# A change to a kernel

A Trainium2 kernel in raw Bass. Each change is traced through the code before it is run; then its result is given, and at the end why.

## The inputs

From the reference program:

~~~python
kernel_name = 'mk_decoder_preln_d2_seqx_r4_0f6842'
~~~

The reference program's inputs, by name, type and shape:

~~~text
x: float32 [32, 256, 256]
ctx_1024: float32 [32, 256, 256]
_lenS2: int32 [32]
L0_attn_wq: float32 [256, 256]
L0_attn_wk_a: float32 [64, 256]
L0_attn_wk_b: float32 [256, 64]
L0_attn_wv_a: float32 [64, 256]
L0_attn_wv_b: float32 [256, 64]
L0_attn_wo: float32 [256, 256]
L0_xattn_Wq: float32 [1024, 256]
L0_xattn_bq: float32 [1024]
L0_xattn_Wk: float32 [1024, 256]
L0_xattn_bk: float32 [1024]
L0_xattn_Wv: float32 [1024, 256]
L0_xattn_bv: float32 [1024]
L0_xattn_Wo: float32 [256, 1024]
L0_xattn_bo: float32 [256]
L0_ffn_w_router: float32 [256]
L0_ffn_W1: float32 [256, 1024]
L0_ffn_b1: float32 [1024]
L0_ffn_W2: float32 [1024, 256]
L0_ffn_b2: float32 [256]
L1_attn_Wq: float32 [256, 256]
L1_attn_bq: float32 [256]
L1_attn_Wk: float32 [256, 256]
L1_attn_bk: float32 [256]
L1_attn_Wv: float32 [256, 256]
L1_attn_bv: float32 [256]
L1_attn_Wo: float32 [256, 256]
L1_attn_bo: float32 [256]
L1_xattn_Wq: float32 [256, 256]
L1_xattn_Wk: float32 [256, 256]
L1_xattn_Wv: float32 [256, 256]
L1_xattn_Wo: float32 [256, 256]
L1_ffn_weight: float32 [256, 256]
L1_ffn_alpha: float32 [1]
L1_ffn_bias: float32 [256]
~~~

## The kernel

This version passes the check below. Parts that the changes do not touch are left out, as marked.

~~~python
import numpy as np
import concourse.bass as bass
from concourse import mybir
from contextlib import ExitStack
F32 = mybir.dt.float32
BF16 = mybir.dt.bfloat16
I32 = mybir.dt.int32
ALU = mybir.AluOpType
ACT = mybir.ActivationFunctionType
AX = mybir.AxisListType
P = 128
B, S, D = 32, 256, 256
H, HD = 16, 16
XD = 64
FF = 1024
NT = S // P
ND = D // P
HT = P // HD
PAIRS = H // 2
KEEP = int(S * (1.0 - 0.9))
CAP = S // 2
NJ, NU = 16, 16
QUADS = NJ // 2
EPS = 1e-5
BIG = 2.0 ** 64
FAR = 2.0 ** 100
NEG = -(2.0 ** 68)
ROUNDS = (KEEP + 7) // 8
assert KEEP % 8 == 1 and ROUNDS == 4
WEIGHTS = {
    "wq0": [P, ND, D], "wq0s": [P, ND, D], "wlat": [P, ND, P], "wkb": [P, D], "wkbs": [P, D],
    "ropec": [P, D], "ropes": [P, D], "ident": [P, P], "wvb": [P, D], "wo0": [P, ND, D], "hmask": [P, 2], "sel": [P, QUADS, P],
    "xwq": [P, ND, H * XD], "xwk": [P, ND, H * XD], "xwv": [P, ND, H * XD], "xwo": [P, 8, D],
    "xb": [XD, 3, H], "xbo": [P, D], "wrt": [P, ND, P], "w1": [P, ND, FF], "b1": [P, FF // P],
    "w2": [P, FF // P, D], "b2": [1, D],
    "swq": [P, ND, D], "swk": [P, ND, D], "swv": [P, ND, D], "swo": [P, ND, D],
    "sbq": [P, ND], "sbk": [P, ND], "sbv": [P, D], "sbo": [P, D],
    "cwq": [P, ND, D], "cwk": [P, ND, D], "cwv": [P, ND, D], "cwo": [P, ND, D],
    "wt": [P, ND, D], "alpha": [P, 1], "fbias": [P, D],
    "lower": [P, NT, S], "iota": [P, S], "groupq": [8, NJ * H * NU], "groupk": [8, NJ * H * NU],
    "keyid": [P, NT],
}
FIRST = list(WEIGHTS)[:12]
def runs(text):
    return "".join(t[0] * int(t[1:] or 1) for t in text.split())
ORDER_START = {
    "pe": runs("m21 s m99"), "act": runs("m99"), "dve": runs("m20 s m99"), "pool": runs("m99"),
}
ORDER_FIRST = {
    "pe": runs("""
        h4 m h4 m h2 m h m h m h2 m h2 m2 h2 m2 h m3 h m h m h3 m2 h3 m2 h2 m h m h3 m2 h2 m h3 m3 h t m h m h m h m h m2 h13 m h5 t h t h t
        h t m h2 t m h2 m h m h m t h2 m t h t h t h m2 h t2 h t2 h m t h m t h t2 h m h2 m t h4 t2 m t h2 m h m t h3 t m2 t h t m h m t m h
        m2 t h m t h t m h m2 t h t m t m2 t m t h m t h m t h t h2 t h9 t h"""),
    "act": runs("""
        m h12 m h3 m h m h2 m h m h17 t h2 m h5 m2 h5 m h m h5 m h m h5 m2 h6 m2 h6 m2 h m h m h m2 h m h m h m h12 t h2 t5 h t2 h4 m t2 m
        t2 h4 m2 h m t h m h3 t4 h2 t h3 t h t3 h3 t h t h2 t2 h t3 h2 t2 h3 t4 h3 t h t h4 t h t h t h5 t h t4 h2 t h3 m t h t2 m h5 t2 h
        t2 m2 t h5 t m2 h m t3 h m t m t3 h m t m h m t m2 h t h t3 m t m t3 m2 t3 m t4 h m t h3 t h4 t"""),
    "dve": runs("""
        h t h2 m h m13 h m5 h m h14 m3 h4 m h11 t m h t h t h m3 t12 m t m t2 m t2 m t3 h m2 t m t4 h2 m t3 h t h m t m t h m2 h t3 h t h m
        t m3 t h t3 h t h t4 h3 t2 h t18 h3 m2 h m h7 t3 h2 t m h t"""),
    "pool": runs("""
        h m h3 m3 h8 m h t h2 t h2 t h t h m2 t15 h t3 h t h t5 h t m t2 h t3 h2 t3 h t15 h4 t"""),
}
ORDER_LAST = {
    "pe": runs("""
        h2 t h c2 t h t h t h t h c h t h c h3 c t c2 h t c h t h t h m h t h c2 h t c2 t2 c h c2 t h2 c2 t c t c t c2 t c2 h2 t c t c2 t c
        h2 c2 t c m h c h2 m2 t c h t h2 t m c m h c h2 t m2 h t m t h m t m h m c m h t h2 m h2 m t m2 t m2 t m2 h m h m t m t h t h2 m t
        m2 h3 t h t h4 m h2 m2 h c h t m t m h t m t c2 t h3 c h2 t c h3 t2 h2 t h2 c t h t h t c h t c3 t h c t h t2 h2 c t c h4 c2 t h t c
        t c h c t c2 h t2 h2 t h c2 t h3 t c2 t c h t h c h t h c2 h c t h t h c t c t h t h t c2 h c t h2 t h8 c h c t c t c t c t c h t c2
        t3 c t2 c t2 c t2 c t c t c t2 c2 t c5 t c t2 c3 t c2 t c t2 c t c2 t4 c3 t3 c t5 c15 t c18"""),
    "act": runs("""
        h c h3 c t c h t4 m t2 h2 t2 h2 t2 h4 c t2 h3 c h t h t h t3 h t h t h2 t h t2 h4 t3 h2 t h t h3 t3 c h4 c t2 c2 t2 c t c t h4 t c3
        t3 h c t c t c t2 c2 t h t h3 c2 h t c t h c t c h4 t h t c m t2 m h m h2 t h3 t h t m2 h2 c t h3 t h t4 h3 t h2 t h t h c t2 h2 t3
        h m h t m2 t m t m t2 m2 t m t m h t m h m h t2 m h m2 h t h m t h m4 h t h c h t5 m c h t h2 t2 c h t c h t h3 t h t h2 t h t h t2
        h t h2 t h2 t3 h4 t2 h t3 h2 t h2 t3 h4 t2 h2 t h t h t2 h4 t3 h c t h5 t2 c h c t h5 t c t c t2 c2 h t c2 h t4 h2 t h2 c t h c t h3
        t2 h2 t2 h c2 t2 c h3 t h2 t c h c t2 h t h t c2 t h t c t h t h t3 c t4 h t h c h2 t h c h c h t c3 t9 h t22 c t4 c2 t2 c2 t3 c t2
        c3 t2 c t c2 t c2 t c t2 c t4 c2 t2 c t3 c t12 c t6 c t4 c2 t c17 t c7"""),
    "dve": runs("""
        t h2 c3 t m t c2 t h2 m t9 m c2 t c2 t5 c t2 c2 t c t c3 h c5 t3 h t2 h t4 h t3 h t6 h t4 h t h t h m c3 t3 h t3 c3 h2 c t2 m h t m
        c h c t m5 h m h t m4 t m4 t7 h3 t2 h t h8 t4 c h2 c t c t h t2 m3 t c m h2 t2 h t11 c t c2 t7 c2 t c t c2 h t c2 t c3 t h c h c2 t2
        h2 t3 h t3 h3 t6 h t h t5 h t2 h t2 h t2 h t h t7 c t c t c t2 h4 c4 h3 t h2 t h2 t c t2 h c3 h c2 h t3 c4 t c2 t2 c t2 c t8 h t c2
        t5 c t c2 t4 c2 t c t24 c3 t3 c t c t c t2 c t4 c t4 c t5 c5 t c24"""),
    "pool": runs("""
        c2 t c h t2 h2 t h m t12 c m t3 m h t11 h t4 h t3 h c3 h t4 h t h2 t m t5 h t h t c t2 h t2 c2 h t h t h t12 h t6 h c t3 h t3 h t3 h
        t6 h t3 h t3 h t h t8 h3 c5 t c t20 c t12 h t9 c2 t c t8 c t2 c7"""),
}
ORDER = {
    "pe": runs("""
        h3 c t c t h c t c t c h c2 t c h t h2 c h c h t h c h c h t h t c t c h2 c h c t c h c2 h t c t c t h c2 m h t h c2 h c h c2 h2 t c
        h t c t c h3 c t m h2 t h t2 c h2 m c m2 t h m2 t h2 m t m2 t h2 m h m t h m h m t m t m t m4 t m3 c h t m h t m3 t m2 h m h t m h t
        m t m h4 t h4 t h c t h3 c t h t c t c2 t m c h2 c2 h t h2 c2 h t h2 c h t h c t h c t h c2 h t c h t c h c2 t c h t c2 h2 c2 t h2
        c3 t h2 c t h c t h2 c t h c h2 t h m t c t c h2 m2 t m h m2 h2 t m t m h2 m t m h2 m2 t h t m t m t m2 t m3 h m3 t m t h m3 t m h
        m2 h t m h t m t m h4 t h4 t h c h t h2 c t h c t c t c h c2 t c h t h c h2 c h t h c h c h t h t c t c h2 c h c t c h c h c t c t c
        t h c2 h t h c2 h c2 h c m h2 t c h t c t c h2 c t m h3 t h t2 c h2 m c m2 t h m2 t h m h t m h t m h m h m h t m h m t m t m t m5 t
        c m2 h t m h t m3 t m h m2 h t m h t m t m h4 t h4 t h c h3 c t2 h t c t c2 m t c2 h2 c h2 t h c2 h t h2 c h t h c t h c t h c h c t
        c h t c h c2 t c h c t c h2 c2 t h c3 t h3 c t h c t h c h t h c h2 t h m t c t c h2 m2 t m h m2 h2 m t m h t h m t m h2 m2 t h t m
        t m t m2 t m4 h m2 t m t h m3 t m h m2 h t m h t m t m h5 c h t h2 t h t h"""),
    "act": runs("""
        h2 c h t c h c h t h c t2 h t2 c h t5 h t h2 t h3 m t h2 t2 h t h2 t h t h2 t c2 h2 c t2 h2 t c2 h t h t2 c h2 t c2 t h2 t h2 c t c2
        h t h3 t c3 h4 t c h t h2 c t h3 c t c h t c h2 t h3 t h t c t h4 t h t3 h m t h2 t h3 t c h t h t h3 m4 t4 h2 t2 h t h t h t h2 t4
        m t m t m2 t m2 t m t c m2 t4 m2 t h m3 h t3 m2 t m2 h t h t m t h t m h t h2 c h c t h t h t c t3 h t3 c h t h t h7 t3 h2 t2 h3 t2
        h t h2 c t h2 t c2 h t h c2 t h2 t c t c t m t h2 t c h4 t c3 h4 t2 c3 h2 t h2 c t3 h t c h5 c2 h t c h t h4 t3 h c h5 t4 h t h m h
        t h c h3 t m t2 h m h m t m t h3 t2 h t2 h3 t3 h2 t5 m t m t m t2 m4 t2 m2 t2 m2 t h m3 t h t2 m2 t m h m t h m t2 h t m h t h c h2
        t h c h2 c t h t c t4 h c h t4 h t h2 t h3 t h t h3 t m t h t h t h2 t c2 h t h t h2 c t c2 t h t c h t h2 t c2 t h2 t h2 c t c t c
        h4 t c3 h4 t2 c h c h2 t h3 c t c h t c h t h4 t c h t2 h4 t h t3 h m t h2 t h3 t c t h2 t h2 m4 t3 h t h2 t h t h t h t h t h t4 m
        t m2 t c m2 t m2 t2 m2 t4 m2 h t m3 h t3 m2 t m2 t h2 t m t h t m h t h2 t h c h2 t h c t c t2 h t2 c h t3 h t h6 t3 h t h4 t3 h t h
        c t h3 c2 t h t h c2 t h2 t3 c m c t h2 t c h4 t c3 h4 t c t c2 h2 t h2 c t4 c h6 c2 h t c h t h4 t h t2 c h5 t4 h t h m t c h4 t h
        t2 m h2 m2 t m t h t h3 t h t2 h2 t h t h t6 m t m t2 m t m4 t2 m2 t2 m2 t h m3 h t3 m h m t m t m h m t2 h t m h t h2 t c"""),
    "dve": runs("""
        c2 t h c h t c t2 c h2 t c4 m c2 t4 c t c t2 c2 t c3 t c3 t2 m t8 m t2 h t3 h2 t h t h t h t4 h2 t c3 m h t h t h t c t c h c t c t2
        h2 t4 c t2 m2 h m2 h m2 t m4 t m3 t m2 t m t4 h t2 h2 t2 h t5 h t2 c h6 m h2 m2 t2 m t2 h3 c t c t2 c h c t2 h c3 m c t c2 t2 c3 t c
        t4 c6 t13 m h t2 h2 m t h2 t4 h2 t3 h m h t c3 t h t2 c h c h c t c h t4 c h t3 h t m3 t m2 h m3 t m4 t m2 t m t2 m t3 h t h2 t2 h
        t7 h t h6 m2 h m t m h t3 h c2 t h c t2 h2 c t c h t c3 m c3 t c t3 c t2 c t c t c3 t c3 t7 m t3 h m t5 h2 t h t2 h2 t3 h t h t c3 h
        m t h t h c t c t h c t c h t2 h t4 c t h2 m2 t m4 t m4 t m5 t m t6 h t h2 t3 h t5 h t h6 c m3 t h m t3 c h2 c2 h t2 h t c h t h t
        c3 m c t c2 t2 c2 t c t c t3 c6 t12 h m t2 h2 t m t h t2 h t2 h2 t3 h m h t c3 t h2 t2 c2 h c t c t2 h t2 h t c t2 h t m4 t m4 h t
        m4 t m t2 m3 t3 h t2 h t h t h t7 h t h6 m3 h t3 m h t h2 t c"""),
    "pool": runs("""
        c2 t h t2 c h2 t h t6 c t2 m t9 h2 t m t2 m h t h t3 h c t c t2 c t2 h t2 h t h t4 m t3 h c h t3 m t6 h2 t c2 t3 h2 t3 h t3 c t6 h
        t5 m t h t h m t3 h t2 h c2 t h c t7 h2 t4 m t3 h2 t2 c t h t6 c t2 h t m t h c h t3 h t3 c t9 h t3 h m h t3 m t2 h t c t c t h t2 h
        c t4 h2 t2 m t2 c t3 h2 m t9 h c2 t2 h t h t h t6 c t2 h t7 h t2 m t h t3 m h t h t2 c3 t2 h t4 h2 t h t5 m t3 h2 t3 h t5 c h t2"""),
}
LAPS = 4
FILL = {"t": ["00020100", "02010111", "00020101", "02010011"],
        "h": ["20111000100", "00211000000", "00121000100", "01111100000"],
        "c": ["00", "12", "21", "12"],
        "m": ["110", "010", "110", "010"]}
FILL_FIRST = {"t": ["02221000"],
        "h": ["21122000220", "22221000002"],
        "m": ["020", "100"]}
FILL_LAST = {"t": ["22200100", "22201000", "22222222"],
        "h": ["12000121000", "22222011000"],
        "c": ["10", "00", "12", "12"],
        "m": ["000"]}
COUNTS = dict(crs_ex=16, crs_k=1, crs_kT=1, crs_m3=1, crs_m3p=1, crs_nm=16, crs_on=2, crs_onT=1, crs_ont=1, crs_ot=2, crs_ott=1, crs_pv=8, crs_q=1,
              crs_qT=2, crs_rd=2, crs_s=16, crs_sp=4, crs_st=16, crs_v=1, crs_va=1, crs_x=1, crs_y=1, ctxA_in=16, ctxB_in=16, dveC=1,
              dveH=2, dveT=240, hm_ev=48, hm_ex=32, hm_nm=8, hm_o=8, hm_ot=8, hm_pn=8, hm_proj=12, hm_pt=8, hm_rr=8, hm_s=8, hm_tr=8,
              hm_vev=4, hm_vtr=4, hm_x2=1, hm_xb=1, hm_y=1, latT=1, lat_ps=1, len_in=16, lin_o=1, lin_xb=1, lin_y=1, ln0_rstd=1, ln0_stat=5,
              ln0_tr=1, ln0_xT=1, ln0_xn=2, ln1_rstd=1, ln1_stat=5, ln1_tr=1, ln1_xT=1, ln1_xn=2, ln2_rstd=1, ln2_stat=5, ln2_tr=1,
              ln2_xT=1, ln2_xn=2, ln3_rstd=1, ln3_stat=5, ln3_tr=1, ln3_xT=1, ln3_xn=2, ln4_rstd=1, ln4_stat=5, ln4_tr=1, ln4_xT=1,
              ln4_xn=2, ln5_rstd=1, ln5_stat=5, ln5_tr=1, ln5_xT=1, ln5_xn=2, mask_row=2, md_e=8, md_gate=1, md_h=2, md_hid=8, md_pickT=1,
              md_ptr=1, md_sel=1, md_selT=1, md_sps=1, md_srow=1, md_u=1, md_x3=2, md_xh=1, md_y=1, md_yff=1, mla_ex=16, mla_k=1, mla_kT=1,
              mla_m3=1, mla_m3p=1, mla_nm=16, mla_on=2, mla_onT=1, mla_ont=1, mla_ot=2, mla_ott=1, mla_pv=8, mla_q=1, mla_qT=2, mla_rd=2,
              mla_s=16, mla_sp=4, mla_st=16, mla_v=1, mla_va=1, mla_x=1, mla_y=1, sp_mul=16, sp_nm=16, sp_sc=16, sp_tk=16, sp_top=16,
              sp_xb=1, spa_ex=32, spa_k=1, spa_kT=2, spa_nm=16, spa_on=2, spa_onT=1, spa_ont=1, spa_ot=8, spa_ott=1, spa_pt=16, spa_pv=8,
              spa_q=1, spa_qT=4, spa_rd=2, spa_s=16, spa_tr=16, spa_v=1, spa_va=1, spa_x=1, spa_y=1, stored=16, x_in=16)
def program(nc, x_in, ctx_in, lens_in, w_in, out):
    es = ExitStack()
    with es:
        def sb(name, shape, dt=F32):
            return es.enter_context(nc.sbuf_tensor(name, shape, dt))
        def sem(name):
            return es.enter_context(nc.semaphore(name))
        skip = ("groupq", "groupk", "wt", "wq0s", "wkbs", "ropec", "ropes", "sel")
        w = {n: sb(n, shape) for n, shape in WEIGHTS.items() if n not in skip}
        weff = sb("weff", [P, ND, D])
        ones = sb("ones", [P, P])
        mask_lhs = sb("mask_lhs", [P, P], BF16)
        ident_b = sb("ident_b", [P, P], BF16)
        sel_b = sb("sel_b", [P, QUADS, P], BF16)
        sbq2 = sb("sbq2", [P, 2, ND])
        half_neg = sb("half_neg", [P, NT])
        bq8 = sb("bq8", [XD, H])
        tern = sb("tern", [P, 4])
        def banks(name, n):
            return [es.enter_context(nc.psum_tensor(f"{name}{i}", [P, 512], F32)) for i in range(n)]
        bankT, bankM, bankH = banks("bankT", 2), banks("bankM", 4), banks("bankH", 2)
        def norm_buffers(p):
            return dict(st=sb(p + "_st", [P, NT, 6]), mv=sb(p + "_mv", [P, NT, 2]), rs=sb(p + "_rs", [P, NT]),
                        xn=sb(p + "_xn", [P, NT, D]), xT=sb(p + "_xT", [P, ND, S]))
        xin = sb("xin", [P, NT, D])
        xa = sb("xa", [P, NT, D])
        x3b = sb("x3b", [P, NT, D])
        x4 = sb("x4", [P, NT, D])
        ctxA = sb("ctxA", [P, ND, S])
        ctxB = sb("ctxB", [P, ND, S])
        lnH, lnT, lnM = norm_buffers("lnH"), norm_buffers("lnT"), norm_buffers("lnM")
        def attention_buffers(p, ln):
            return dict(kT=sb(p + "kT", [P, ND, S]), q2=sb(p + "q2", [P, ND, 2, S]), va=sb(p + "va", [P, NT, H, 2 * HD]),
                        ot=sb(p + "ot", [P, 4, S]), on=ln["xn"], onT=ln["xT"], rd=sb(p + "rd", [P, 2, NT, HT]))
        bufM = attention_buffers("m_", lnM)
        bufM.update(nm=sb("m_nm", [P, NT, QUADS, 2]), res=sb("m_res", [P, NT, QUADS, 2]),
                    sp=sb("m_sp", [P, NT, 2, 32], BF16), m3=sb("m_m3", [P, 2 * S], BF16),
                    pT=[sb(f"m_pT{k}", [P, 2, 2 * S]) for k in range(2)])
        lnF = dict(st=sb("lnF_st", [P, NT, 6]), mv=sb("lnF_mv", [P, NT, 2]), rs=sb("lnF_rs", [P, NT]),
                   xn=bufM["pT"][0][:, 0, :].rearrange("p (t d) -> p t d", t=NT), xT=bufM["pT"][0][:, 1, :].rearrange("p (d s) -> p d s", d=ND))
        latT = lnF["xn"][:, 0, :]
        bufT = attention_buffers("t_", lnT)
        bufT.update(nm=sb("t_nm", [P, H, NT]), pr=sb("t_pr", [P, 2, NT, S]), pt=sb("t_pt", [P, 2, NT, S]))
        sc = sb("sc", [P, 3, NT, S])
        wk = sb("wk", [P, 2, NT, S])
        m8 = sb("m8", [P, 2, ROUNDS - 1, NT, 8])
        m8_last = sb("m8_last", [P, 2, NT, 16])
        mx0 = sb("mx0", [P, H, NT])
        taken = sp_ = bufT["pr"]
        xq_area = sb("xq_area", [P, NJ * H * NU])
        xk_area = sb("xk_area", [P, NJ * H * NU])
        xqT = xq_area[0:XD + 8, :].rearrange("p (g h u) -> p g (h u)", g=2 * NJ, h=H)
# ... lines 198 to 238 left out
        class Signals(dict):
            def __missing__(self, name):
                self[name] = sem(name)
                return self[name]
        g = Signals()
        with nc.Block() as block:
            @block.sync
            def _(sp):
                for n in FIRST:
                    sp.dma_start(w[n][:], w_in[n]).then_inc(s_w, 16)
                sp.dma_start(xin[:], x_in[0]).then_inc(g["x_in"], 16)
            @block.vector
            def _(dve):
# ... lines 252 to 255 left out
                nc.vector.memset(half_neg[:], -0.5).then_inc(s_set, 1)
                nc.vector.memset(m8_last[:], -BIG).then_inc(s_set, 1)
                nc.vector.memset(bufM["va"][:], 1.0).then_inc(s_set, 1)
                nc.vector.memset(bufT["va"][:], 1.0).then_inc(s_set, 1)
                dve.wait_ge(s_w, 16 * len(FIRST))
                for wt, ws, wide in ((w["wq0"], w["wq0s"], True), (w["wkb"], w["wkbs"], False)):
                    cos, sin = w["ropec"][:], w["ropes"][:]
                    if wide:
                        cos, sin = (a.unsqueeze(1).broadcast_to([P, ND, D]) for a in (cos, sin))
                    nc.vector.tensor_tensor(wt[:], wt[:], cos, ALU.mult).then_inc(s_rope, 1)
                    nc.vector.tensor_tensor(ws[:], ws[:], sin, ALU.mult).then_inc(s_rope, 1)
                dve.wait_ge(s_rope, 4)
                nc.vector.tensor_tensor(w["wq0"][:], w["wq0"][:], w["wq0s"][:], ALU.add).then_inc(s_rope, 1)
                nc.vector.tensor_tensor(w["wkb"][:], w["wkb"][:], w["wkbs"][:], ALU.add).then_inc(s_rope, 1)
                nc.vector.tensor_copy(ident_b[:], w["ident"][:]).then_inc(s_set, 1)
                nc.vector.tensor_copy(sel_b[:], w["sel"][:]).then_inc(s_set, 1)
                dve.wait_ge(s_set, 2)
                for r in range(0, P, 32):
                    one = nc.vector.memset(mask_lhs[r:r + 1, :], 1.0)
                one.then_inc(s_set, 1)
                dve.wait_ge(s_rope, 6)
                dve.wait_ge(s_set, 11)
        n0 = 11
        def load_others(sp):
            for n in others:
                sp.dma_start(w[n][:], w_in[n]).then_inc(s_w2, 16)
            sp.dma_start(xq_area[XD:XD + 8, :], w_in["groupq"]).then_inc(s_group, 16)
            sp.dma_start(xk_area[XD:XD + 8, :], w_in["groupk"]).then_inc(s_group, 16)
            sp.wait_ge(s_w2, 16 * len(others))
            sp.wait_ge(s_group, 32)
        def setup_pe(pe):
            pe.wait_ge(s_set, n0 + 1)
            nc.tensor.matmul(bankH[0][:, 0:1], ones[:], tern[:, 0:1], start=True, stop=True).then_inc(s_sum, 1)
            yield
        def setup_dve(dve):
            dve.wait_ge(s_w2, 16 * len(others))
            nc.vector.tensor_reduce(tern[:, 0:1], w["wt"][:], AX.XY, ALU.add,
                                    apply_absolute_value=True).then_inc(s_set, 1)
            nc.vector.tensor_scalar(bq8[:], w["xb"][:, 0, :], XD ** -0.5, None, ALU.mult).then_inc(s_set, 1)
            for j in range(2):
                nc.vector.tensor_scalar(sbq2[:, j, :], w["sbq"][:], w["hmask"][:, j:j + 1], None, ALU.mult).then_inc(s_set, 1)
            dve.wait_ge(s_sum, 1)
            nc.vector.tensor_scalar(tern[:, 1:2], bankH[0][:, 0:1], 1.0 / (D * D), 0.7, ALU.mult, ALU.mult).then_inc(s_set, 1)
            nc.vector.tensor_scalar(tern[:, 2:3], bankH[0][:, 0:1], 1.0 / (D * D), -0.7, ALU.mult, ALU.mult).then_inc(s_set, 1)
            dve.wait_ge(s_set, n0 + 6)
            nc.vector.tensor_scalar(weff[:], w["wt"][:], tern[:, 1:2], w["alpha"][:, 0:1], ALU.is_gt, ALU.mult).then_inc(s_set, 1)
            nc.vector.tensor_scalar(tern2[:], w["wt"][:], tern[:, 2:3], w["alpha"][:, 0:1], ALU.is_lt, ALU.mult).then_inc(s_set, 1)
            dve.wait_ge(s_set, n0 + 8)
            nc.vector.tensor_tensor(weff[:], weff[:], tern2[:], ALU.subtract).then_inc(s_set, 1)
            dve.wait_ge(s_set, n0 + 9)
            yield
        lap = {"n": 0}
        first, last = {}, {}
        def name_of(s):
            return next(n for n, x in g.items() if x is s)
        def owner(name):
            for letter, begins in (("c", ("crs_", "ln4_", "ln5_", "lin_", "len_in", "mask_row", "ctxB_in", "stored", "dveC")),
                                   ("m", ("mla_", "lat", "ln0_", "x_in", "ctxA_in")), ("h", ("hm_", "md_", "ln1_", "ln2_", "dveH")),
                                   ("t", ("sp_", "spa_", "ln3_", "dveT"))):
                if name.startswith(begins):
                    return letter
        def here(letter):
            return letter in first and first[letter] <= lap["n"] <= last[letter]
        def at(s, v):
            name = name_of(s)
            return s, v + (lap["n"] - first[owner(name)]) * COUNTS[name]
        def past(eng, *names):
            for n in names:
                o = owner(n)
                before = min(lap["n"], last[o] + 1) - first[o] if o in first else 0
                if before > 0:
                    eng.wait_ge(g[n], before * COUNTS[n])
        def fill(letter, place, to):
            table = {"loop": FILL, "first": FILL_FIRST, "last": FILL_LAST}.get(lap["of"], {})
            if letter in table:
                for _ in range(int(table[letter][lap["n"] - first[letter]][place])):
                    nc.tensor.matmul(to, w["xwq"][:, 0, 0:P], w["xwq"][:, 1, 0:P], start=True, stop=True)
        def ln_dve(dve, k, x, ln):
            for t in range(NT):
                nc.vector.bn_stats(ln["st"][:, t, :], x[:, t, :]).then_inc(g[f"ln{k}_stat"], 1)
            yield
            dve.wait_ge(*at(g[f"ln{k}_stat"], 2))
            for t in range(NT):
                nc.vector.bn_aggr(ln["mv"][:, t, :], ln["st"][:, t, :]).then_inc(g[f"ln{k}_stat"], 1)
        def ln_pool(pool, k, ln):
            yield
            pool.wait_ge(*at(g[f"ln{k}_stat"], 4))
            nc.gpsimd.tensor_scalar(ln["rs"][:], ln["mv"][:, :, 1], EPS, 1.0, ALU.add, ALU.mult).then_inc(g[f"ln{k}_stat"], 1)
            yield
            pool.wait_ge(*at(g[f"ln{k}_stat"], 5))
            nc.gpsimd.tensor_tensor(ln["rs"][:], ln["rs"][:], half_neg[:], ALU.pow).then_inc(g[f"ln{k}_rstd"], 1)
        def ln_dve2(dve, k, x, ln):
            dve.wait_ge(*at(g[f"ln{k}_rstd"], 1))
            for t in range(NT):
                nc.vector.tensor_scalar(ln["xn"][:, t, :], x[:, t, :], ln["mv"][:, t, 0:1], ln["rs"][:, t:t + 1],
                                        ALU.subtract, ALU.mult).then_inc(g[f"ln{k}_xn"], 1)
        def ln_pe(pe, k, ln, bank, free=None):
            yield
            pe.wait_ge(*at(g[f"ln{k}_xn"], 2))
            if free is not None:
                pe.wait_ge(*at(free, 1))
            for d in range(ND):
                for t in range(NT):
                    last = nc.tensor.transpose(bank[:, d * S + t * P:d * S + (t + 1) * P],
                                               ln["xn"][:, t, d * P:(d + 1) * P], w["ident"][:])
            last.then_inc(g[f"ln{k}_tr"], 1)
        def ln_act(act, k, ln, bank):
            yield
            act.wait_ge(*at(g[f"ln{k}_tr"], 1))
            nc.scalar.activation(ln["xT"][:].rearrange("p d s -> p (d s)"), bank[:], ACT.Copy).then_inc(g[f"ln{k}_xT"], 1)
        def project_T(bank, wt, xT, done):
            for e in range(ND):
                for d in range(ND):
                    last = nc.tensor.matmul(bank[:, e * S:(e + 1) * S], wt[:, d, e * P:(e + 1) * P], xT[:, d, :],
                                            start=(d == 0), stop=(d == ND - 1))
            last.then_inc(done, 1)
        def project_N(bank, xT, wt, done):
            for t in range(NT):
                for d in range(ND):
                    last = nc.tensor.matmul(bank[:, t * D:(t + 1) * D], xT[:, d, t * P:(t + 1) * P], wt[:, d, :],
                                            start=(d == 0), stop=(d == ND - 1))
            last.then_inc(done, 1)
        def strip(pr):
            return pr // 4, 32 * (pr % 4)
        def at_scores(n, b, bank, i, masked=False):
            m, t = i // 2, i % 2
            for x in range(2):
                if masked:
                    r = strip(2 * m + x)[1]
                    nc.tensor.matmul(bank[x][:], mask_lhs[r:r + 32, :], mrow[r:r + 32].rearrange("p t s -> p (t s)"), start=True, stop=False,
                                     skip_group_check=True)
            for j in range(2):
                for x in range(2):
                    e, r = strip(2 * m + x)
                    last = nc.tensor.matmul(bank[x][:, j * S:(j + 1) * S], b["q2"][r:r + 32, e, j, t * P:(t + 1) * P],
                                            b["kT"][r:r + 32, e, :], start=not masked, stop=True, skip_group_check=masked)
                    if j == 1:
                        last.then_inc(g[n + "_s"], 1)
        def scores_max(dve, n, b, banks, u):
            yield
            dve.wait_ge(*at(g[n + "_s"], u + 1))
            i, x = u // 2, u % 2
            nc.vector.tensor_reduce(b["nm"][:, i % 2, 2 * (i // 2) + x, :], banks[u % 4][:].rearrange("p (j s) -> p j s", j=2),
                                    AX.X, ALU.max, negate=True).then_inc(g[n + "_nm"], 1)
        def shift_split(pool, n, b):
            view = lambda t: t[:].rearrange("p t k j -> p t j k")
            part3 = lambda i: b["sp"][:, :, :, 0:3 * QUADS].rearrange("p t j (k i) -> p t j k i", i=3)[:, :, :, :, i]
            yield
            pool.wait_ge(*at(g[n + "_nm"], 2 * PAIRS))
            nc.gpsimd.tensor_copy(part3(0), view(b["nm"])).then_inc(g[n + "_sp"], 1)
            pool.wait_ge(*at(g[n + "_sp"], 1))
            nc.gpsimd.tensor_tensor(view(b["res"]), view(b["nm"]), part3(0), ALU.subtract).then_inc(g[n + "_sp"], 1)
            pool.wait_ge(*at(g[n + "_sp"], 2))
            nc.gpsimd.tensor_copy(part3(1), view(b["res"])).then_inc(g[n + "_sp"], 1)
            pool.wait_ge(*at(g[n + "_sp"], 3))
            nc.gpsimd.tensor_tensor(part3(2), view(b["res"]), part3(1), ALU.subtract).then_inc(g[n + "_sp"], 1)
        def shift_rows(pe, n, b, bank):
            yield
            pe.wait_ge(*at(g[n + "_sp"], 4))
            for j in range(2):
                for t in range(NT):
                    for r in range(0, P, 32):
                        last = nc.tensor.matmul(bank[r:r + 32, (2 * j + t) * P:(2 * j + t + 1) * P], b["sp"][:, t, j, :], ident_b[:],
                                                start=True, stop=True)
            last.then_inc(g[n + "_m3p"], 1)
        def shift_copy(act, n, b, bank):
            yield
            act.wait_ge(*at(g[n + "_m3p"], 1))
            nc.scalar.activation(b["m3"][:], bank[:], ACT.Copy).then_inc(g[n + "_m3"], 1)
        def at_scores_T(pe, n, b, bank, i):
# ... lines 426 to 430 left out
            elif i >= 2:
                pe.wait_ge(*at(g[n + "_ex"], 2 * i - 1))
            else:
                pe.wait_ge(*at(g[n + "_ex"], 1))
            for x in range(2):
# ... lines 436 to 442 left out
        def exps_T(act, n, b, bank, i, bias=None):
            c = i % 2
            for x in range(2):
                yield
                act.wait_ge(*at(g[n + "_st"], 2 * i + x + 1))
                if x == 0 and i >= 2:
                    act.wait_ge(*at(g[n + "_pv"], i - 1))
                if i == 0 and bias is not None:
                    act.wait_ge(*at(g["mask_row"], 2))
                nc.scalar.activation(b["pT"][c][:, x, :], bank[(0, 1, 3)[(2 * i + x) % 3]][:], ACT.Exp,
                                     bias=0.0 if bias is None else bias[:, c:c + 1]).then_inc(g[n + "_ex"], 1)
        def at_values_T(pe, n, b, bank, i):
            m, c = i // 2, i % 2
            yield
            pe.wait_ge(*at(g[n + "_ex"], 2 * i + 2))
            if i == 4:
                pe.wait_ge(*at(g[n + "_ot"], 1))
            for x in range(2):
                for j in range(2):
                    r = 32 * (2 * x + j)
                    last = nc.tensor.matmul(bank[r:r + 32, S * (m % 2):S * (m % 2 + 1)], b["va"][:, c, 4 * m + 2 * x + j, :],
                                            b["pT"][c][:, x, S * j:S * (j + 1)], start=(c == 0), stop=(c == 1))
            last.then_inc(g[n + "_pv"], 1)
        def at_copy_ot(act, n, b, bank, half):
            yield
            act.wait_ge(*at(g[n + "_pv"], 4 * (half + 1)))
            nc.scalar.activation(b["ot"][:, 2 * half:2 * half + 2].rearrange("p c s -> p (c s)"), bank[:], ACT.Copy).then_inc(g[n + "_ot"], 1)
        def at_transpose(pe, n, b, bank, u):
            yield
            pe.wait_ge(*at(g[n + "_ex"], 2 * (u + 1)))
            pe.wait_ge(*at(g["sp_sc"], min(H, 2 * (u // 2 + 1) + u % 2 + 1)))
            for c in range(NT):
                for j in range(2):
                    last = nc.tensor.transpose(bank[:, (2 * c + j) * P:(2 * c + j + 1) * P],
                                               b["pr"][:, u % 2, j, c * P:(c + 1) * P], w["ident"][:])
            last.then_inc(g[n + "_tr"], 1)
        def at_copy_pt(act, n, b, bank, u):
            yield
            act.wait_ge(*at(g[n + "_tr"], u + 1))
            if u >= 2:
                act.wait_ge(*at(g[n + "_pv"], u // 2))
            nc.scalar.activation(b["pt"][:, u % 2].rearrange("p c s -> p (c s)"), bank[:], ACT.Copy).then_inc(g[n + "_pt"], 1)
        def at_values(pe, n, b, bank, i):
            m, t = i // 2, i % 2
            yield
            pe.wait_ge(*at(g[n + "_pt"], 2 * i + 2))
            for c in range(NT):
                for x in range(2):
                    for j in range(2):
                        r = 32 * (2 * x + j)
                        last = nc.tensor.matmul(bank[r:r + 32, 0:P], b["va"][:, c, 4 * m + 2 * x + j, :],
                                                b["pt"][:, x, c, j * P:(j + 1) * P], start=(c == 0), stop=(c == NT - 1))
            last.then_inc(g[n + "_pv"], 1)
        def at_copy_step(act, n, b, bank, i):
            yield
            act.wait_ge(*at(g[n + "_pv"], i + 1))
            nc.scalar.activation(b["ot"][:].rearrange("p c s -> p (c s)")[:, i * P:(i + 1) * P], bank[:, 0:P], ACT.Copy).then_inc(g[n + "_ot"], 1)
        def at_out_pe1(pe, n, b, banks, copies):
            yield
            pe.wait_ge(*at(g[n + "_ot"], copies))
            for half in range(2):
                for q in range(4):
                    to = 2 * (q % 2) + q // 2
                    last = nc.tensor.transpose(banks[half][:, to * P:(to + 1) * P],
                                               b["ot"][:, 2 * half + q // 2, (q % 2) * P:(q % 2 + 1) * P], w["ident"][:])
            last.then_inc(g[n + "_ott"], 1)
        def at_out_dve(dve, n, b, banks):
            yield
            dve.wait_ge(*at(g[n + "_ott"], 1))
            view = lambda k: banks[k][:].rearrange("p (t h c) -> p t h c", t=NT, c=2 * HD)
            for half in range(2):
                nc.vector.reciprocal(b["rd"][:, half], view(half)[:, :, :, HD]).then_inc(g[n + "_rd"], 1)
            for half in range(2):
                yield
                dve.wait_ge(*at(g[n + "_rd"], half + 1))
                nc.vector.tensor_tensor(b["on"][:, :, half * P:(half + 1) * P].rearrange("p t (h c) -> p t h c", c=HD),
                                        view(half)[:, :, :, 0:HD],
                                        b["rd"][:, half].unsqueeze(3).broadcast_to([P, NT, HT, HD]), ALU.mult).then_inc(g[n + "_on"], 1)
        def at_out_pe2(pe, n, b, bank):
            yield
            pe.wait_ge(*at(g[n + "_on"], 2))
            for e in range(ND):
                for t in range(NT):
                    last = nc.tensor.transpose(bank[:, e * S + t * P:e * S + (t + 1) * P], b["on"][:, t, e * P:(e + 1) * P], w["ident"][:])
            last.then_inc(g[n + "_ont"], 1)
        def at_out_act(act, n, b, bank):
            yield
            act.wait_ge(*at(g[n + "_ont"], 1))
            nc.scalar.activation(b["onT"][:].rearrange("p e s -> p (e s)"), bank[:], ACT.Copy).then_inc(g[n + "_onT"], 1)
        def copy_q2(act, b, bank, ready, done, bias=None):
            yield
            act.wait_ge(*at(ready, 1))
            for j in range(2):
                if bias is None:
                    nc.scalar.activation(b["q2"][:, :, j, :], bank[:].rearrange("p (e s) -> p e s", e=ND), ACT.Identity,
                                         scale=w["hmask"][:, j:j + 1]).then_inc(done, 1)
                else:
                    for e in range(ND):
                        nc.scalar.activation(b["q2"][:, e, j, :], bank[:, e * S:(e + 1) * S], ACT.Identity,
                                             scale=w["hmask"][:, j:j + 1], bias=bias[:, j, e:e + 1]).then_inc(done, 1)
                        yield
        def copy_all(act, dst, bank, ready, done):
            yield
            act.wait_ge(*at(ready, 1))
            nc.scalar.activation(dst[:].rearrange("p e s -> p (e s)"), bank[:], ACT.Copy).then_inc(done, 1)
        def copy_values(act, n, b, bank):
            yield
            act.wait_ge(*at(g[n + "_v"], 1))
            nc.scalar.activation(b["va"][:, :, :, 0:HD], bank[:].rearrange("p (t h c) -> p t h c", t=NT, c=HD),
                                 ACT.Copy).then_inc(g[n + "_va"], 1)
        def add_rows(dve, out, bank, rows, ready, done):
            dve.wait_ge(*at(ready, 1))
            nc.vector.tensor_tensor(out[:].rearrange("p t d -> p (t d)"), bank[:], rows[:].rearrange("p t d -> p (t d)"), ALU.add).then_inc(done, 1)
        TURNS = ["v0", "v1", "v2", "ln", "v3", "q0", "t0", "q1", "t1", "q2", "t2", "q3", "t3", "k0", "k1", "k2", "k3"]
        def turn_read(n):
            kind, i = TURNS[n][0], int(TURNS[n][1]) if TURNS[n] != "ln" else 0
            if kind == "l":
                return g["ln1_xT"], 1
            if kind == "t":
                return g["hm_vev"], i + 1
            return g["hm_ev"], 4 * (4 * "vqk".index(kind) + i + 1)
        def tensor_h(pe):
            for n, what in enumerate(TURNS):
# ... lines 566 to 569 left out
                elif n == 1:
                    past(pe, "md_x3")
                else:
                    pe.wait_ge(*at(*turn_read(n - 2)))
                if what == "ln":
# ... lines 575 to 580 left out
                elif what[0] == "t":
                    v = int(what[1])
                    if v == 0:
                        pe.wait_ge(*at(g["hm_ev"], 16))
                    for i in range(8):
                        last = nc.tensor.transpose(bank[:, i * XD:(i + 1) * XD], xvT[:, v * 8 + i, :], w["ident"][0:XD, 0:XD])
                    last.then_inc(g["hm_vtr"], 1)
                else:
                    quad = int(what[1])
                    if what == "q0":
                        pe.wait_ge(*at(g["ln1_xT"], 1))
# ... lines 592 to 598 left out
            for s in range(QUADS + 3):
                if s >= 3:
# ... lines 601 to 603 left out
                    if q == 0:
                        pe.wait_ge(*at(g["hm_vev"], 4))
                    else:
                        pe.wait_ge(*at(g["hm_ot"], q))
                    for i in range(4):
# ... lines 609 to 657 left out
            for k in range(2):
                yield
                if k == 0:
                    pe.wait_ge(*at(g["md_selT"], 1))
                else:
                    pe.wait_ge(*at(g["md_pickT"], 1))
                for f in range(4):
# ... lines 665 to 680 left out
        def scalar_h(act):
            for k in range(12):
# ... lines 683 to 685 left out
                for hp in range(2):
# ... lines 687 to 690 left out
                    for o in range(2):
                        h = 4 * quad + 2 * hp + o
                        nc.scalar.activation(dst[0:XD, :, 8 * h:8 * h + 8].rearrange("p (j a) u -> p j a u", a=2),
                                             bankH[1 - TURNS.index("vqk"[which] + str(quad)) % 2][o * XD:(o + 1) * XD, hp * S:(hp + 1) * S].rearrange("p (a u j) -> p j a u", a=2, j=NJ),
                                             ACT.Identity, bias=bias[:, h:h + 1],
                                             scale=(XD ** -0.5 if which == 1 else 1.0)).then_inc(g["hm_ev"], 1)
                if k == 2:
                    yield from ln_act(act, 1, lnH, bankH[1 - TURNS.index("ln") % 2])
# ... lines 699 to 820 left out
        def tensor_t(pe):
# ... lines 822 to 834 left out
            for i in range(PAIRS):
                if i + 1 < PAIRS:
                    yield
                    if i == 0:
                        pe.wait_ge(*at(g["sp_sc"], 2))
                    else:
                        pe.wait_ge(*at(g["spa_ot"], i))
                    at_scores("spa", b, bankT, i + 1)
# ... lines 843 to 860 left out
            def raw(u):
                yield
                act.wait_ge(*at(g["spa_s"], u + 1))
                if u >= 3:
                    act.wait_ge(*at(g["sp_mul"], u - 2))
                nc.scalar.activation(sc[:, u % 3].rearrange("p t s -> p (t s)"), bankT[u % 2][:], ACT.Copy).then_inc(g["sp_sc"], 1)
# ... lines 867 to 882 left out
        def vector_t(dve):
# ... lines 884 to 895 left out
            for u in range(H):
# ... lines 897 to 904 left out
                for r in range(ROUNDS):
                    if r:
                        yield
                    for t in range(NT):
                        if r:
                            link.wait(n0 + 2 * NT * r - NT + 1 + t)
                        top = m8[:, k, r, t, :] if r < ROUNDS - 1 else m8_last[:, k, t, 7:15]
                        link.inc(nc.vector.max(top, src[:, t, :]))
                    for t in range(NT):
                        link.wait(n0 + 2 * NT * r + 1 + t)
                        take = m8[:, k, r, t, :] if r < ROUNDS - 1 else m8_last[:, k, t, 0:8]
                        m = nc.vector.match_replace(out=wk[:, k, t, :], in_to_replace=take, in_values=src[:, t, :], imm_value=-BIG)
                        if r == ROUNDS - 1 and t == NT - 1:
                            m.then_inc(g["sp_top"], 1)
                        else:
                            link.inc(m)
                    src = wk[:, k]
# ... lines 922 to 945 left out
        def tensor_at(pe, n, masked):
# ... lines 947 to 963 left out
            for i in range(9):
# ... lines 965 to 968 left out
                if i in (2, 6):
                    fill("c" if masked else "m", i // 4 + (not masked), bankM[2][:, S:S + P])
            yield from at_out_pe1(pe, n, b, [bankM[3], bankM[2]], 2)
            yield from at_out_pe2(pe, n, b, bankM[2])
        def scalar_at(act, n, bias=None):
            b = bufM
            yield from shift_copy(act, n, b, bankM[2])
            for i in range(8):
                yield from exps_T(act, n, b, bankM, i, bias)
                if i == 5:
                    yield from at_copy_ot(act, n, b, bankM[2], 0)
            yield from at_copy_ot(act, n, b, bankM[2], 1)
            yield from at_out_act(act, n, b, bankM[2])
        def vector_at(dve, n):
            for u in range(2 * PAIRS):
                yield from scores_max(dve, n, bufM, bankM, u)
            yield from at_out_dve(dve, n, bufM, [bankM[3], bankM[2]])
# ... lines 986 to 1005 left out
        def scalar_c(act):
            yield from copy_all(act, bufM["kT"], bankM[0], g["crs_k"], g["crs_kT"])
            yield from copy_values(act, "crs", bufM, bankM[1])
            yield from ln_act(act, 4, lnF, bankM[0])
            yield from copy_q2(act, bufM, bankM[1], g["crs_q"], g["crs_qT"])
            yield from scalar_at(act, "crs", keymask)
            yield from ln_act(act, 5, lnM, bankM[2])
# ... lines 1013 to 1037 left out
        def pool_c(pool):
            yield from ln_pool(pool, 4, lnF)
            yield from shift_split(pool, "crs", bufM)
            yield from ln_pool(pool, 5, lnM)
            yield
            pool.wait_ge(*at(g["ln5_xn"], 2))
            nc.gpsimd.tensor_tensor(x4[:], x4[:], w["fbias"][:].unsqueeze(1).broadcast_to([P, NT, D]), ALU.add).then_inc(g["lin_xb"], 1)
        def tensor_m(pe):
            b = bufM
            yield from ln_pe(pe, 0, lnF, bankM[0])
            yield
            pe.wait_ge(*at(g["ln0_xT"], 1))
            fill("m", 0, bankM[1][:, S:S + P])
            for d in range(ND):
                last = nc.tensor.matmul(bankM[1][:, 0:S], w["wlat"][:, d, :], lnF["xT"][:, d, :], start=(d == 0), stop=(d == ND - 1))
            last.then_inc(g["lat_ps"], 1)
            project_T(bankM[0], w["wq0"], lnF["xT"], g["mla_q"])
            yield
            pe.wait_ge(*at(g["latT"], 1))
            for e in range(ND):
                last = nc.tensor.matmul(bankM[1][:, e * S:(e + 1) * S], w["wkb"][:, e * P:(e + 1) * P], latT, start=True, stop=True)
            last.then_inc(g["mla_k"], 1)
            yield
            pe.wait_ge(*at(g["mla_qT"], 2))
            for t in range(NT):
                last = nc.tensor.matmul(bankM[0][:, t * D:(t + 1) * D], latT[:, t * P:(t + 1) * P], w["wvb"][:], start=True, stop=True)
            last.then_inc(g["mla_v"], 1)
            yield from tensor_at(pe, "mla", False)
            yield
            pe.wait_ge(*at(g["mla_onT"], 1))
            project_N(bankM[3], b["onT"], w["wo0"], g["mla_y"])
        def scalar_m(act):
            b = bufM
            yield from ln_act(act, 0, lnF, bankM[0])
            yield
            act.wait_ge(*at(g["lat_ps"], 1))
            nc.scalar.activation(latT, bankM[1][:, 0:S], ACT.Copy).then_inc(g["latT"], 1)
            yield from copy_q2(act, b, bankM[0], g["mla_q"], g["mla_qT"])
            yield from copy_all(act, b["kT"], bankM[1], g["mla_k"], g["mla_kT"])
            yield from copy_values(act, "mla", b, bankM[0])
            yield from scalar_at(act, "mla")
        def vector_m(dve):
            yield
            dve.wait_ge(*at(g["x_in"], 16))
            if here("c"):
                dve.wait_ge(*at(g["ln4_xn"], 2))
            yield from ln_dve(dve, 0, xin, lnF)
            yield
            if here("c"):
                dve.wait_ge(*at(g["crs_pv"], 8))
            ln_dve2(dve, 0, xin, lnF)
            yield from vector_at(dve, "mla")
            yield
            add_rows(dve, xin, bankM[3], xin, g["mla_y"], g["mla_x"])
        def pool_m(pool):
            yield from ln_pool(pool, 0, lnF)
            yield from shift_split(pool, "mla", bufM)
        def chain(eng, name):
            def link(ins):
                link.inc(ins)
                link.wait(link.n)
            def inc(ins):
                link.n += 1
                ins.then_inc(g[name], 1)
                return ins
            def wait(v):
                eng.wait_ge(*at(g[name], v))
            link.n = 0
            link.inc = inc
            link.wait = wait
            return link
        END = object()
        def laps(letter, make):
            for k in range(first[letter], last[letter] + 1):
                it, more = make(), True
                while more:
                    lap["n"] = k
                    more = next(it, END) is not END
                    yield
        def woven(name, eng, streams):
            order = {"start": ORDER_START, "first": ORDER_FIRST, "last": ORDER_LAST, "loop": ORDER}[lap["of"]]
            for letter in order[name]:
                if letter in streams:
                    next(streams[letter], END)
        def passes(which, **spans):
            lap["of"] = which
            first.clear()
            last.clear()
            batch = {}
            for k, (b, lo, hi) in spans.items():
                first[k], last[k], batch[k] = lo, hi, b
            n = max(last.values()) + 1
            start = which == "start"
            streams = lambda **all: {k: laps(k, v) for k, v in all.items() if k in first}
            with nc.Block() as block:
                @block.sync
                def _(sp):
                    for k in range(n):
                        lap["n"] = k
                        nth = lambda letter: batch[letter] + (k - first[letter])
                        if here("c"):
                            past(sp, "crs_k", "crs_v", "mask_row")
                            sp.dma_start(ctxB[:], ctx_in[nth("c")]).then_inc(g["ctxB_in"], 16)
                            sp.dma_start(lenb[:], lens_in[nth("c")]).then_inc(g["len_in"], 16)
                        if here("m"):
                            if here("h"):
                                sp.wait_ge(*at(g["hm_xb"], 1))
                                sp.wait_ge(*at(g["ln1_xn"], 2))
                            if not start:
                                sp.dma_start(xin[:], x_in[nth("m")]).then_inc(g["x_in"], 16)
                            if here("h"):
                                sp.wait_ge(*at(g["hm_proj"], 12))
                            sp.dma_start(ctxA[:], ctx_in[nth("m")]).then_inc(g["ctxA_in"], 16)
                            sp.wait_ge(*at(g["ctxA_in"], 16))
                        if here("c"):
                            sp.wait_ge(*at(g["lin_o"], 1))
                            sp.dma_start(out[nth("c")], x4[:]).then_inc(g["stored"], 16)
                            sp.wait_ge(*at(g["stored"], 16))
                    if start:
                        load_others(sp)
                @block.tensor
                def _(pe):
                    woven("pe", pe, streams(t=lambda: tensor_t(pe), h=lambda: tensor_h(pe), c=lambda: tensor_c(pe), m=lambda: tensor_m(pe)) | ({"s": setup_pe(pe)} if start else {}))
                @block.scalar
                def _(act):
                    woven("act", act, streams(t=lambda: scalar_t(act), h=lambda: scalar_h(act), c=lambda: scalar_c(act),
                                              m=lambda: scalar_m(act)))
                @block.vector
                def _(dve):
                    woven("dve", dve, streams(t=lambda: vector_t(dve), h=lambda: vector_h(dve), c=lambda: vector_c(dve),
                                              m=lambda: vector_m(dve)) | ({"s": setup_dve(dve)} if start else {}))
                @block.gpsimd
                def _(pool):
                    woven("pool", pool, streams(t=lambda: pool_t(pool), h=lambda: pool_h(pool), c=lambda: pool_c(pool), m=lambda: pool_m(pool)))
            with nc.Block() as block:
                @block.sync
                def _(sp):
                    sp.sem_clear(range(min(s.num for s in g.values()), max(s.num for s in g.values()) + 1))
        nb = out.shape[0]
        loops = (nb - 3) // LAPS
        rest = nb - loops * LAPS
        passes("start", m=(0, 0, 0))
        passes("first", m=(1, 0, 1), h=(0, 0, 1), t=(0, 1, 1))
        with nc.Fori(0, (loops - 1) * LAPS + 1, LAPS) as i:
            passes("loop", m=(i + 3, 0, LAPS - 1), h=(i + 2, 0, LAPS - 1), t=(i + 1, 0, LAPS - 1), c=(i, 0, LAPS - 1))
        spans = dict(h=(nb - rest + 2, 0, rest - 3), t=(nb - rest + 1, 0, rest - 2), c=(nb - rest, 0, rest - 1))
        if rest > 3:
            spans["m"] = (nb - rest + 3, 0, rest - 4)
        passes("last", **spans)
def layouts(inp):
    c = lambda a: np.ascontiguousarray(a)
    f = np.float32
    i = {k: np.asarray(v) for k, v in inp.items()}
    rows = lambda a, n=P: c(a.reshape(a.shape[0] // n, n, a.shape[1]).transpose(1, 0, 2))
    swap = np.arange(D) ^ 1
    head = np.arange(H, dtype=f)[:, None]
    inv = f(1.0) / f(10000.0) ** (np.arange(0, HD, 2, dtype=f) / f(HD))
# ... lines 1195 to 1198 left out
    ropes = np.repeat(sin * np.where(np.arange(D) % 2 == 0, -1.0, 1.0)[None, :], P, 0)
    padrow = lambda a, top: np.concatenate([a, np.zeros((P - a.shape[0], a.shape[1]), f)][:: 1 if top else -1], 0)
    wide = lambda v: c(np.broadcast_to(v[None, :], (P, v.shape[0])))
    cols = lambda v, n=P: c(v.reshape(-1, n).T)
    u8 = np.tile(np.arange(8), 2 * NJ * H)
# ... lines 1204 to 1224 left out
    }
    w = {k: c(v if v.dtype == f else v.astype(f)) for k, v in w.items()}
    x = c(i["x"].reshape(-1, NT, P, D).transpose(0, 2, 1, 3))
    ctx = c(i["ctx_1024"].reshape(-1, S, ND, P).transpose(0, 3, 2, 1))
    return w, x, ctx, c(np.broadcast_to(i["_lenS2"].reshape(-1, 1, 1), (i["_lenS2"].size, P, 1)))
def declare(nc, nb):
    ext = lambda n, s, dt, k="ExternalInput": nc.dram_tensor(n, tuple(s), dt, kind=k).ap()
    w_in = {n: ext("w_" + n, s, F32) for n, s in WEIGHTS.items()}
    x_in = ext("x_in", (nb, P, NT, D), F32)
    ctx_in = ext("ctx_in", (nb, P, ND, S), F32)
    lens_in = ext("lens_in", (nb, P, 1), I32)
    out = ext("out", (nb, P, NT, D), F32, "ExternalOutput")
    program(nc, x_in, ctx_in, lens_in, w_in, out)
def kernel(**inputs):
    import concourse.bacc as bacc
    from concourse.bass_utils import run_bass_kernel_spmd
    w, x, ctx, lens = layouts(inputs)
    arrays = {"w_" + k: v for k, v in w.items()}
    arrays.update(x_in=x, ctx_in=ctx, lens_in=lens)
    nc = bacc.Bacc("TRN2", target_bir_lowering=False, num_devices=1, dynamic_dma_scratch_size=1024)
    declare(nc, B)
    r = run_bass_kernel_spmd(nc, [arrays], core_ids=[0])
    y = r.results[0]["out"]
    return np.ascontiguousarray(y.transpose(0, 2, 1, 3).reshape(B, S, D))
~~~

## The check

Each version is built for the chip and then run in the instruction-level simulator with its race detector on. The run must end, and the outputs must be finite and agree with the reference within bounds. A version can fail by a data race, a semaphore race, a deadlock, NaN or inf, wrong values, a read of memory that it has not written, or a refusal by the build. The simulator fills memory that was never written with NaN and refuses most reads of bytes that still belong to an earlier tile. The race detector takes semaphore waits and drains, with what follows from them, as order. Queue order serves between TensorE's matmuls and transposes, except in the row-tile case below; on another engine it does not order a compute instruction's write after an earlier compute instruction's read, whatever the distance. It also counts as data races, when nothing orders them, two engines on one PSUM bank and 32-partition quadrant, reads included; two matmuls from different row tiles of one tiling mode into one bank and quadrant; and two Pool instructions in which different Q7 cores both read or both write the same 16 partitions, the cores being counted from each operand's start partition. A wait on an engine's compute instruction covers its earlier compute instructions. Most reads of SBUF or PSUM bytes last written under another tensor's name are refused, padding included.

## Change 1, to the kernel above

~~~diff
--- before.py
+++ after.py
@@ -1,3 +1,4 @@
+import collections
 import numpy as np
 import concourse.bass as bass
 from concourse import mybir
@@ -119,7 +120,16 @@
         t5 m t h t h m t3 h t2 h c2 t h c t7 h2 t4 m t3 h2 t2 c t h t6 c t2 h t m t h c h t3 h t3 c t9 h t3 h m h t3 m t2 h t c t c t h t2 h
         c t4 h2 t2 m t2 c t3 h2 m t9 h c2 t2 h t h t h t6 c t2 h t7 h t2 m t h t3 m h t h t2 c3 t2 h t4 h2 t h t5 m t3 h2 t3 h t5 c h t2"""),
 }
-LAPS = 4
+PLANNED = 4
+LAPS = 28
+def whole(order):
+    seen, kept = collections.Counter(), []
+    for letter in order:
+        seen[letter] += 1
+        if seen[letter] <= order.count(letter) // PLANNED * PLANNED:
+            kept.append(letter)
+    return "".join(kept)
+ORDER = {engine: whole(order) * (LAPS // PLANNED) for engine, order in ORDER.items()}
 FILL = {"t": ["00020100", "02010111", "00020101", "02010011"],
         "h": ["20111000100", "00211000000", "00121000100", "01111100000"],
         "c": ["00", "12", "21", "12"],
@@ -328,7 +338,7 @@
         def fill(letter, place, to):
             table = {"loop": FILL, "first": FILL_FIRST, "last": FILL_LAST}.get(lap["of"], {})
             if letter in table:
-                for _ in range(int(table[letter][lap["n"] - first[letter]][place])):
+                for _ in range(int(table[letter][(lap["n"] - first[letter]) % len(table[letter])][place])):
                     nc.tensor.matmul(to, w["xwq"][:, 0, 0:P], w["xwq"][:, 1, 0:P], start=True, stop=True)
         def ln_dve(dve, k, x, ln):
             for t in range(NT):
~~~

### Trace

1. The diff, hunk by hunk.
- Hunk 1 adds `import collections`. No memory is touched.
- Hunk 2 sets `PLANNED = 4` and `LAPS = 28`, adds `whole`, and rebuilds `ORDER`. For each engine every letter is cut to a multiple of 4 entries and the string is repeated 7 times. This alters the spans given to `passes`, the trip count of `nc.Fori`, and the top value of every semaphore in `g` during the loop pass.
- Hunk 3 indexes the fill table modulo its length. It touches the filler matmuls, for example the ones into `bankM[1][:, S:S + P]` and `bankM[2][:, S:S + P]`.

2. Batch cover. With `nb` = 32, `loops = (32 - 3) // 28` = 1 and `rest` = 4. Before, `loops` = 7 and `rest` = 4. The loop is now `Fori(0, 1, 28)`, one trip with i = 0. For m: start 0, first 1 and 2, loop 3 to 30, last 31. For h: first 0 and 1, loop 2 to 29, last 30 and 31. For t: first 0, loop 1 to 28, last 29 to 31. For c: loop 0 to 27, last 28 to 31. Every batch comes once per letter, and the largest loop index is 30, inside 32. The last pass has the same spans as before.

3. Does `whole` leave exactly the entries a stream needs? `laps` yields once per segment, so a body with k yields takes k + 1 entries per lap. `pool_c` has 2 + 1 + 2 + 1 = 6 yields, so 7 entries, or 28 for four laps. Its letters in `ORDER["pool"]` run 11 on the first line, 9 on the second and 9 on the third: 29. The count disagrees by one. The 29th only resumes an exhausted `laps`, which `next(..., END)` accepts. `29 // 4 * 4` = 28, so `whole` drops that surplus entry, and it is the last c.

4. More counts. `pool_m` has 3 yields, 4 entries, 16 for four laps, and the string holds 5 + 6 + 5 = 16. `vector_m` has 1 + 1 + 1 + 16 + 3 + 1 = 23 yields, 24 entries, 96 for four laps. The seven dve lines hold 4, 21, 19, 7, 21, 12 and 12: 96. Repeated seven times this is 672 = 28 × 24, so no segment is lost. For h and t the yields lie partly in left-out lines, so their totals cannot be formed. Their original strings had to supply at least four full laps, or waits of the first version would have missed increments. A remainder under 4 is cut without loss.

5. Could the repeated order drift? Where a letter has exactly four laps per copy, each copy begins with all streams at a lap boundary: 4, 8, up to 24. Thus lap 4 of m, h, t and c takes the relative order that lap 0 had, and lap 7 that of lap 3. In the counted streams there is no drift.

6. What the old barrier did. At each old back edge a Block ended and `sp.sem_clear` ran, after every fourth lap. Now laps 3 and 4 meet without either. Question: does lap 4 still use values that assume zero? `at` returns `v + (lap["n"] - first[owner]) * COUNTS[name]`. For `g["mla_ex"]` at lap 4 the base is 64, at lap 27 it is 432. `crs_pv` at lap 4 gives 8 + 32 = 40. The counters run on from the preceding laps with matching bases. `chain.wait` goes through `at` too: `dveT` at lap 4 has base 960.

7. Does a reuse wait exist at lap 4 where lap 0 had none? `past` computes `before = min(lap["n"], last[o] + 1) - first[o]`. At lap 0 this is 0 and no wait comes out; at lap 4 it is 4, and at lap 27 it is 27. So `past(pe, "md_x3")` waits for 8 at lap 4, which is both increments of laps 0 to 3. `past(sp, "crs_k", "crs_v", "mask_row")` waits for 4, 4 and 8 before `ctxB` and `lenb` are overwritten. These are the guards that laps 1 to 3 already used. They are full counts, not tied to a place in the interleaving.

8. Inputs shared across the new seam. For `xin`, sp at lap 4 waits `hm_xb` at 1 + 4·1 = 5 and `ln1_xn` at 2 + 8 = 10 before the load, so h's lap 4 reads are over. `vector_m` waits `x_in` at 16·5 = 80 before `bn_stats`. Increments of two loads cannot fill the same threshold: the load of lap 5 is issued only after h lap 5 has read what m lap 4 wrote. `ctxA` waits `hm_proj` at 12·5 = 60. `x4` is stored after `lin_o` of the lap, and sp then waits `stored`. Writers of `x4` in the next lap sit in `vector_t`, `vector_c` and `pool_c`, partly left out.

9. Shared `bufM`. `lnF["xn"]` is `pT[0][:, 0, :]`. `vector_m` waits `ln4_xn` before it rewrites the statistics and `crs_pv` = 8 + 8n before it writes `xn`; `here("c")` holds for all 28 laps. The return handoff, m lap 3 to c lap 4, begins in `tensor_c` and `vector_c`, partly left out. It occurred in the old code between m lap 0 and c lap 1 by the same functions, whose waits scale with the lap, so the printed code gives no lap-4 exception.

10. Could a cycle arise at the seam? Inside one copy the instruction order is the old four-lap order. Waits added at lap 4 point at increments of laps 0 to 3, which stand earlier in every engine's queue than anything of the new copy. Sync's lap 3 ends on `lin_o` and `stored` of lap 3, also first-copy work, before it loads for lap 4. An order that completed with a barrier between copies therefore also completes with waits pointing back only.

11. Fill. Lap 4 uses row 0, lap 27 row 3. In place 0, the h row 0 holds 2 while rows 1 to 3 hold 0. Is a filler at a nonzero lap start unguarded? `FILL_FIRST["h"][1]` and `FILL_LAST["h"][1]` both start with 2 at lap 1, so this filler is already emitted behind an earlier lap; its exact line in `tensor_h` is left out. For m, place 0 is 1 at rows 0 and 2, and the call stands after the `ln0_xT` wait. Tables shorter than four rows keep their indexes, since the first and last passes stay within their length.

12. Semaphore size. The largest is `dveT`, 240·28 = 6720, against 960 before; `hm_ev` reaches 1344 and DMA ones 448. The Trainium skill does not say what a semaphore can hold. It says completion increments for DMA come in 16s, which `COUNTS` keeps. No memory is added, so no space sum is needed.

13. Weighing. The riskiest new access is the lap-4 reuse of buffers and banks that the barrier used to separate, such as `ctxB` and the h banks. It is closed by `before = min(lap["n"], last[o] + 1) - first[o]` in `past` and by the lap term in `at`. What remains open is a hidden transitive order that held only inside the old four-lap patterns, or a limit on semaphore values. No printed line shows either. The forecast is that the version passes.

Verdict before the run: it passes the check (chance of passing: 84 in 100).

### Result

The version passed the check. It also gave the right result on a Trainium2 chip.

## Why change 1 passed

A near version deadlocked:

~~~text
DeadlockException: Deadlock detected!
simulate(): machine quiescent with 42 timeline(s) still parked — deadlock:
  core 0 I-32536: parked on SemWait { wait: SyncWait { sync_type: semaphore, id: 223, ant_name: Some("crs_q"), wait_mode: sem_ge_imm, wait_value: Some(5), wait_reg: None }, receive_overhead_ns: 8 }
  core 0 I-3591: parked on SemWait { wait: SyncWait { sync_type: semaphore, id: 137, ant_name: Some("hm_xb"), wait_mode: sem_ge_imm, wait_value: Some(5), wait_reg: None }, receive_overhead_ns: 0 }
[cut]
~~~

From that version to this one:

~~~diff
--- before.py
+++ after.py
@@ -1,2 +1,3 @@
+import collections
 import numpy as np
 import concourse.bass as bass
@@ -122,4 +123,12 @@
 PLANNED = 4
 LAPS = 28
+def whole(order):
+    seen, kept = collections.Counter(), []
+    for letter in order:
+        seen[letter] += 1
+        if seen[letter] <= order.count(letter) // PLANNED * PLANNED:
+            kept.append(letter)
+    return "".join(kept)
+ORDER = {engine: whole(order) * (LAPS // PLANNED) for engine, order in ORDER.items()}
 FILL = {"t": ["00020100", "02010111", "00020101", "02010011"],
         "h": ["20111000100", "00211000000", "00121000100", "01111100000"],
@@ -1118,5 +1127,5 @@
         def woven(name, eng, streams):
             order = {"start": ORDER_START, "first": ORDER_FIRST, "last": ORDER_LAST, "loop": ORDER}[lap["of"]]
-            for letter in order[name] * (LAPS // PLANNED if lap["of"] == "loop" else 1):
+            for letter in order[name]:
                 if letter in streams:
                     next(streams[letter], END)
~~~

The easiest place to break is the repetition of the planned letter strings. A stream consumes one letter per segment, so each copy must hold exactly four laps' worth. `ORDER["pool"]` holds 29 c entries. `pool_c` has 6 yields, so it takes 7 entries a lap and 28 for four laps. In one four-lap pass the 29th only meets an exhausted stream, and `next(streams[letter], END)` absorbs it.

The near version repeated the raw string: `order[name] * (LAPS // PLANNED ...)`. There the surplus entry starts lap 4, and each further copy shifts c by one more segment against m. Its run stopped on `crs_q` and `hm_xb`, both with `wait_value: Some(5)`. With count 1 each, 5 is `1 + 4 * 1`: lap 4, the first lap of the second copy. The waiters are likely `copy_q2` on the scalar queue and the sync block's `hm_xb` wait. The message does not name what blocked them, and whether the pool surplus alone suffices is not run.

`if seen[letter] <= order.count(letter) // PLANNED * PLANNED` cuts 29 to 28, so each copy starts at a lap boundary. Values that once restarted after `sem_clear` now grow through `at` and `past`. The rule comes from the code: in-order queues with blocking waits need consistent segment orders.

The trace in hindsight. The forecast was right. Steps 3 to 5 decided it: 29 c entries against 28 needed, with m at 16 on pool and 96 on dve, all of which recount correctly, and hence no drift. Step 4 leaves a gap: for h and t the floor to a multiple of four removes a surplus only when it is under four, and their yields lie partly in left-out lines; the passing run settles that here. Steps 9 and 11 also rested on left-out parts of `tensor_c`, `vector_c` and `tensor_h`. Step 13 ranked buffer reuse as riskiest, while the near version broke on the seam order of steps 3 and 5. The result settles the doubts about hidden four-lap ordering and about semaphore values up to 6720, in the simulator and in the chip run.

To carry over. When a hand-planned interleaving string is repeated to cover more laps, count each stream's entries per copy against its segments per lap: a surplus harmless at the end of one pass shifts every later copy and can deadlock in-order queues. Then check that wait values and reuse guards scale with the lap once the clearing barrier is gone.
